# A change to a kernel

A Trainium2 kernel in Tile. Each change is traced through the code before it is run; then its result is given, and at the end why.

## The inputs

The reference program's inputs, by name, type and shape:

~~~text
x: float32 [8, 16, 256, 256]
L0_conv_weights: float32 [3, 3, 16, 8, 16]
L1_conv_base_weight: float32 [16, 16, 9, 9]
L1_conv_spline_weight: float32 [16, 16, 9, 9, 8]
L1_conv_spline_scaler: float32 [16, 16, 9, 9]
L1_conv_bias_weight: float32 [16]
L2_conv_Wq: float32 [256, 256]
L2_conv_bq: float32 [256]
L2_conv_Wk: float32 [256, 256]
L2_conv_bk: float32 [256]
L2_conv_Wv: float32 [256, 256]
L2_conv_bv: float32 [256]
L3_conv_weight: float32 [16, 16, 3, 3]
~~~

## The kernel

This version passes the check below. Parts that the changes do not touch are left out, as marked.

~~~python
import heapq
from contextlib import ExitStack
import numpy as np
import concourse.bass as bass
import concourse.tile as tile
from concourse import mybir
from concourse._compat import with_exitstack
F32 = mybir.dt.float32
AF = mybir.ActivationFunctionType
ALU = mybir.AluOpType
AX = mybir.AxisListType
PSUM = bass.MemoryType.PSUM
DRAM = bass.MemoryType.DRAM
B, C, H, W = 8, 16, 256, 256
P = 128
WP = W + 2
# ... lines 17 to 23 stand in the diff
    hi, lo = p // 16, p % 16
    fold = np.stack([h * 16 + lo[:, None] == np.arange(32)[None, :] for h in range(2)], 1)
    unfold = np.zeros((4, 2, C, 2, 4, P), np.float32)
    for h in range(2):
        for k in range(4):
            unfold[k, h, :, h, k] = np.arange(C)[:, None] == lo[None, :]
    sel = np.stack([16 * g + 8 * h + hi[:, None] == np.arange(32)[None, :] for g in range(2) for h in range(2)], 1)
    spread = np.zeros((4, 2, 2, 8, 2, 2, 8, C), np.float32)
# ... lines 32 to 35 left out
    diff = np.zeros((B, C, C, B), np.float32)
    for i in range(C):
        for a in range(B - 1):
            diff[a, i, i, a] = 1.0
            diff[B - 1, i, i, a] = -1.0
        diff[:, i, i, B - 1] = 1.0 / B
    parts = {
        "pair": 0.5 * (p[:, None] // 2 == p[None, :] // 2),
        "diff": diff.reshape(P, P),
        "fold": fold.reshape(P, 2 * 32),
        "unfold": unfold.reshape(P, 8 * P),
        "sel": sel.reshape(P, 4 * 32),
        "spread": spread.reshape(P, 4 * P),
# ... lines 49 to 61 left out
    at = 0
    cols = []
    for name, a in parts.items():
        a = np.asarray(a, np.float32)
        _CONST[name] = (at, a.shape[1])
        at += a.shape[1]
        cols.append(a)
    return np.ascontiguousarray(np.concatenate(cols, 1))
def _padding():
    z = 1.5 - np.arange(P) % 4
    d = np.abs(np.abs(z) - 2)
# ... lines 73 to 83 stand in the diff
    step = np.float32(-(np.log(10000.0) / n))
    div = np.exp(np.arange(0, n, 2, dtype=np.float32) * step).astype(np.float32)
    ang = (pos * div).astype(np.float32)
    emb = np.zeros((C * n, n), np.float32)
    emb[:, 0::2] = np.sin(ang)
    emb[:, 1::2] = np.cos(ang)
    emb = emb.reshape(C, 2, P, 2, 8, 16)
    return np.ascontiguousarray(emb.transpose(2, 1, 0, 4, 3, 5)).reshape(P, 2, C, n)
def _layout(w0, bw, sw, sc, bias, wq, bq, wk, bk, wv, bv, w3):
    w0 = w0.reshape(3, 3, C, P)
    l0 = np.zeros((2, 2, 4, C, 2, P), np.float32)
# ... lines 95 to 99 left out
    l0 = l0.reshape(2, P, 2 * P).transpose(1, 0, 2)
    sw = sw.transpose(1, 4, 2, 3, 0).reshape(C, 2, 4, 81 * C).transpose(0, 2, 1, 3).reshape(64, 2 * 81 * C)
    sw = np.concatenate([sw, sw])
    sc = np.broadcast_to(sc.transpose(1, 2, 3, 0).reshape(1, C, 1, 81 * C), (2, C, 4, 81 * C)).reshape(P, 81 * C)
    bt = bw.transpose(1, 2, 3, 0).reshape(C, 9, 3, 3, C)
    main = np.zeros((4, C, 9, 3, 2, C), np.float32)
    for ro in range(2):
        for dh in range(3):
            main[ro + dh, :, :, :, ro] = bt[:, :, dh]
    main = np.tile(main.reshape(64, 9 * 96), (2, 1))
    b1 = np.tile(bias, 8).reshape(P, 1)
    qk = np.concatenate([wq.T, wk.T], 1).reshape(2, P, 512).transpose(1, 0, 2)
# ... lines 112 to 123 stand in the diff
    def __init__(self, kind, make):
        self.kind, self.make, self.tile, self.left = kind, make, None, 0
    def __call__(self):
        if self.tile is None:
            self.tile = self.make()
        return self.tile
TIMES = [
    -169.18, -34.09, -135.29, -133.06, -176.05, -184.62, -127.56, -65.38, -81.36, -72.21, -68.03, -394.02,
# ... lines 132 to 141 left out
class _Op:
    __slots__ = ("engine", "us", "run", "lag", "mode", "bufs", "after", "left", "rank")
class _Order:
# ... lines 145 to 148 left out
    def op(self, engine, us, run, reads, writes, lag=0.0, mode=None):
        o = _Op()
        o.engine, o.us, o.run, o.lag, o.mode = engine, us, run, lag, mode
        o.after = []
        before = {}
# ... lines 154 to 156 left out
        for k in writes:
            if k in self.wrote:
                before[self.wrote[k]] = 1
            before.update(dict.fromkeys(self.read.get(k, ())))
        before.pop(o, None)
        for k in reads:
            self.read.setdefault(k, []).append(o)
# ... lines 164 to 166 left out
        for b in before:
            b.after.append(o)
        o.left = len(before)
        o.bufs = list(dict.fromkeys(k[0] for k in [*reads, *writes] if isinstance(k[0], _Buf)))
        for b in o.bufs:
            b.left += 1
        return o
    def run(self, sets):
        ready = []
        for n, ops in enumerate(sets):
            for m, o in enumerate(reversed(ops), 1):
                at = n * self.period + self.times[-m] if n else -1000.0 - m
                o.rank = (at, n, -m)
                if not o.left:
                    heapq.heappush(ready, (o.rank, o))
        while ready:
            held = []
            while True:
                rank, o = heapq.heappop(ready)
                take = {}
                for b in o.bufs:
                    if b.tile is None:
                        take[b.kind] = take.get(b.kind, 0) + 1
                if all(self.free[kind] >= n for kind, n in take.items()):
                    break
                held.append((rank, o))
            for h in held:
                heapq.heappush(ready, h)
            for b in o.bufs:
                if b.tile is None:
# ... lines 197 to 199 left out
            for b in o.bufs:
                b.left -= 1
                self.free[b.kind] += not b.left
            for a in o.after:
# ... lines 204 to 206 left out
class _Net:
    def __init__(self, ctx, tc, d, out):
        self.tc, self.nc, self.d, self.out = tc, tc.nc, d, out
        self.const = ctx.enter_context(tc.tile_pool(name="const", bufs=1))
        self.dram = ctx.enter_context(tc.tile_pool(name="scratch", bufs=1, space=DRAM))
        nc = self.nc
        nc.scalar.preload_act_table_set("natural_log_exp_and_others")
        self.k = {}
        self.constants(self.const, "pair", "diff")
        self.d0 = self.dram.tile([(H + 2) * P * WP + 16], F32, name="d0")
# ... lines 217 to 223 stand in the diff
        at = _CONST[names[0]][0]
        n = sum(_CONST[name][1] for name in names)
        ct = pool.tile([P, n], F32, name=f"ct_{first}")
        self.nc.sync.dma_start(out=ct, in_=self.d["consts"][:, at : at + n])
        for name in names:
            a, w = _CONST[name]
            self.k[name] = ct[:, a - at : a - at + w]
    def rstd(self, pool, var, name):
# ... lines 232 to 234 left out
        nc.vector.tensor_scalar(v, var, EPS, None, ALU.add)
# ... lines 236 to 241 left out
        nc.vector.tensor_scalar(t, t, -0.5, 1.5, ALU.mult, ALU.add)
        nc.vector.tensor_tensor(r, r, t, ALU.mult)
        return r
    def combine(self, pool, psum, avg, mean, var, name):
        nc = self.nc
        n = mean.shape[1]
        ps = psum.tile([P, n], F32, name=f"{name}_pm", tag="gn")
        nc.tensor.matmul(ps, avg, mean, start=True, stop=True)
        m = pool.tile([P, n], F32, name=f"{name}_m")
        nc.vector.tensor_copy(m, ps)
# ... lines 252 to 254 left out
        nc.vector.tensor_tensor(e, e, var, ALU.add)
        ps2 = psum.tile([P, n], F32, name=f"{name}_pv", tag="gn")
        nc.tensor.matmul(ps2, avg, e, start=True, stop=True)
        return m, self.rstd(pool, ps2, name)
    def by_channel(self, pool, psum, m, r, name, sel="same_lo"):
# ... lines 260 to 263 left out
        ps = psum.tile([P, 2, 8], F32, name=f"{name}_pb_{sel}", tag="gn")
        nc.tensor.matmul(ps, self.k[sel], dg, start=True, stop=True)
        out = self.const.tile([P, 2, 8], F32, name=f"{name}_bc_{sel}")
        nc.vector.tensor_copy(out, ps)
        return out
    def stats_bc(self, st, name, sels=("same_lo",)):
        nc, tc = self.nc, self.tc
        pool = self.const
        with tc.tile_pool(name=f"{name}_ps", bufs=1, space=PSUM) as psum:
            mv = pool.tile([P, 2], F32, name=f"{name}_mv")
            nc.vector.bn_aggr(mv, st.rearrange("p n s -> p (n s)"))
            m, r = self.combine(pool, psum, self.k["pair"], mv[:, 0:1], mv[:, 1:2], name)
            return [self.by_channel(pool, psum, m, r, name, sel) for sel in sels]
    def stats0(self):
# ... lines 278 to 280 left out
        with tc.tile_pool(name="s0", bufs=3) as pool, tc.tile_pool(name="s0s", bufs=1) as one:
            st = one.tile([P, n * 8, 6], F32, name="st0")
            for i in range(n):
                t = pool.tile([P, cols], F32, name="xs")
                nc.sync.dma_start(out=t, in_=x[:, i * cols : (i + 1) * cols])
                for j in range(8):
                    nc.vector.bn_stats(st[:, i * 8 + j, :], t[:, j * 512 : (j + 1) * 512])
            with tc.tile_pool(name="g0_ps", bufs=1, space=PSUM) as psum:
                mv = one.tile([P, 2], F32, name="g0_mv")
                nc.vector.bn_aggr(mv, st.rearrange("p n s -> p (n s)"))
                m, r = self.combine(one, psum, self.k["pair"], mv[:, 0:1], mv[:, 1:2], "g0")
                wd = self.const.tile([P, P], F32, name="wd")
                nc.vector.tensor_scalar(wd, self.k["diff"], r, None, ALU.mult)
                pb = psum.tile([P, 1], F32, name="g0_pb", tag="gn")
# ... lines 295 to 298 left out
    def layer0(self, wd, bd, tiles=range(TILES)):
        nc, tc = self.nc, self.tc
        xf = self.d["x"].rearrange("b c h w -> (b c) (h w)")
        last = B - 1
        with ExitStack() as st:
            one = st.enter_context(tc.tile_pool(name="l0_one", bufs=1))
            self.constants(one, "fold", "ident")
            sbuf = st.enter_context(tc.tile_pool(name="l0_sb", bufs=2))
            psum = st.enter_context(tc.tile_pool(name="l0_ps", bufs=1, space=PSUM))
# ... lines 308 to 311 left out
            stats = self.const.tile([P, 2 * TILES, 6], F32, name="st1")
# ... lines 313 to 317 left out
            ROW = P * WP
            ring = []
            for i in range(2):
                t = one.tile([P, 4, WP], F32, name=f"dn{i}")
                nc.vector.memset(t, 0.0)
                ring.append(t)
            for row in (0, H + 1):
                nc.sync.dma_start(
                    out=self.d0[row * ROW : row * ROW + ROW].rearrange("(p w) -> p w", p=P), in_=ring[0][:, 0, :]
                )
                nc.sync.dma_start(
                    out=self.x1[row and 15, :, :, row and 9, row and 1, :].rearrange("b c w -> (b c) w"),
                    in_=ring[0][:, 0, 0:W],
                )
                nc.sync.dma_start(
                    out=self.x1p[:, row and 1, :, row and H // 2, :], in_=ring[0][:, 0, 0:W]
                )
            nc.sync.dma_start(out=self.d0[(H + 2) * ROW :].unsqueeze(0), in_=ring[0][0:1, 0, 0:16])
            places = dict(io=1, kt=2, v=6, sq=2, f=2, ls=2, e=2, rs=2, s=3, pr=2, dd=4)
            banks = dict(x=3, u=2)
            order = _Order({**places, **banks}, 61.05, TIMES)
            def buf(kind, shape, name=None):
                pool = psum if kind in banks else sbuf
                n = {**places, **banks}[kind]
                return _Buf(kind, lambda: pool.tile(shape, F32, name=name or kind, tag=kind, bufs=n))
            def prepare(i, op):
                xs = buf("io", [P, 2, 512], "xs")
                t = ring[i % 2]
                def fetch():
                    nc.sync.dma_start(
                        out=xs().rearrange("p h x -> p (h x)"), in_=xf[:, i * 1024 : i * 1024 + 1024]
                    )
                op("SP", 0.5, fetch, [], [(xs, 0)], lag=6.0)
                ps = buf("x", [P, 2, 512], "pd")
                def products():
                    for h in range(2):
                        nc.tensor.matmul(ps()[:, h], wd, xs()[:, h], start=True, stop=True)
                def move():
                    nc.scalar.activation(
                        t[:, :, 1 : 1 + W], ps().rearrange("p h (r w) -> p (h r) w", w=W), AF.Identity, bias=bd
                    )
                op("PE", 1.75, products, [(xs, 0)], [(ps, 0)], mode="full")
                op("ACT", 1.1, move, [(ps, 0)], [("ring", i % 2)])
                def put():
                    at = (1 + 4 * i) * ROW
                    nc.scalar.dma_start(
                        out=self.d0[at : at + 4 * ROW].rearrange("(r p w) -> p r w", r=4, p=P), in_=t
                    )
                op("ACT", 0.1, put, [("ring", i % 2)], [("d0", i)], lag=8.0)
            def work(i):
                ops = []
                def op(*a, **k):
                    ops.append(order.op(*a, **k))
                if i + 2 < TILES:
                    prepare(i + 2, op)
                kt = [buf("kt", [P, 8 * WP]) for _ in range(2)]
                for h in range(2):
                    for dx in range(2):
                        def fetch(h=h, dx=dx):
                            at = (4 * i + 2 * h) * ROW + dx
                            nc.sync.dma_start(
                                out=kt[h]()[dx * 64 : dx * 64 + 64],
                                in_=self.d0[at : at + 4 * ROW].rearrange("(p f) -> p f", f=8 * WP),
                            )
                        op("SP", 0.5, fetch, [("d0", i), ("d0", i + 2 * h - 1)], [(kt[h], dx)], lag=6.0)
                res = buf("io", [P, 2, 512], "res")
                v = [buf("v", [P, 8, 512]) for _ in range(2)]
                def votes(h, j, g):
                    ps = buf("x", [P, 2, 512], "cv")
                    def products():
                        t = kt[h]().rearrange("p (a w) -> p a w", a=8)
                        for n in range(2):
                            a = 4 * g + 2 * n
                            nc.tensor.matmul(ps()[:, n], w[:, 0, j, :], t[:, a : a + 2, 0:W], start=True, stop=False)
                        for n in range(2):
                            a = 4 * g + 2 * n
                            at = slice(n * 64, n * 64 + 64)
                            nc.tensor.matmul(
                                ps()[:, n], w[at, 1, j, :], t[at, a : a + 2, 2 - n : 2 - n + W], start=False, stop=True
                            )
                    def move():
                        nc.scalar.copy(
                            v[h]()[:, 4 * g : 4 * g + 4, j * W : j * W + W],
                            ps().rearrange("p n (a w) -> p (n a) w", w=W),
                        )
                    op("PE", 3.2, products, [(kt[h], 0), (kt[h], 1)], [(ps, 0), (v[h], "turn")], mode="votes")
                    op("ACT", 1.1, move, [(ps, 0)], [(v[h], g, j)])
# ... lines 405 to 410 left out
                def rows(ap):
                    return ap.rearrange("p (r w) -> p r w", w=W)
                def squash(s, read):
                    n2 = buf("u", [P, P], "n2")
                    f = buf("f", [P, 4, P])
                    for h in range(2):
                        sq = buf("sq", [P, 512])
                        def square(h=h, sq=sq):
                            nc.scalar.activation(rows(sq()), s(h), AF.Square)
                        def add(h=h, sq=sq):
# ... lines 421 to 444 left out
                def factor(f, h, also=()):
                    fb = buf("x", [P, 2, 512], "fb")
                    def products():
                        for b in also:
                            b()
                        for n in range(2):
                            for j in range(2):
                                at = slice(64 * j, 64 * j + 64)
                                nc.tensor.matmul(
                                    fb()[:, j, n * P : n * P + P],
                                    unfold[at, h, 2 * j + n, :],
                                    f()[at, 3],
                                    start=True,
                                    stop=True,
                                )
                    op("PE", 0.6, products, [(f, 3)], [(fb, 0)] + [(b, "taken") for b in also], mode="r64")
                    return fb
                def logits(s, read, f, before):
                    pl = buf("u", [P, 512], "pl")
                    for h in range(2):
# ... lines 465 to 468 left out
                        for g in range(2):
# ... lines 470 to 478 left out
                            def add(h=h, g=g, n=n, pr=pr):
                                for t in range(n):
                                    at = 32 * (0, 2, 1, 3)[t]
# ... lines 482 to 543 left out
                def weighted(rs):
                    s = buf("s", [P, 2, 2, W])
                    for h in range(2):
                        def term(images, h=h):
                            rb = [buf("x", [P, 2, 512], "rb") for _ in images]
                            def products():
                                for pair, r in zip(images, rb):
                                    for n, a in enumerate(pair):
                                        g, j = a // 4, (0, 2, 1, 3)[a % 4]
                                        at = slice(32 * j, 32 * j + 32)
                                        nc.tensor.matmul(
                                            r()[:, n], spread[at, g, h, :], rs()[at], start=True, stop=True
                                        )
# ... lines 557 to 568 left out
                        def add(out, a, b, us):
# ... lines 570 to 602 left out
                for h in range(2):
# ... lines 604 to 606 left out
                    def add(h=h):
# ... lines 608 to 630 left out
            first = []
# ... lines 632 to 636 left out
    def layer1(self, bc, bc4, images=range(B), strips=range(16)):
        nc, tc = self.nc, self.tc
        with ExitStack() as st:
            one = st.enter_context(tc.tile_pool(name="l1_one", bufs=1))
# ... lines 641 to 643 left out
            psum = st.enter_context(tc.tile_pool(name="l1_ps", bufs=1, space=PSUM))
# ... lines 645 to 671 left out
            stats = one.tile([P, 8, 16, 6], F32, name="st2")
            bases_ps = [psum.tile([P, 2, W], F32, name=f"ps1_{i}") for i in range(2)]
            bufs = dict(xr=3, d=3, a=3, e=3, res=4, rs=4, y=2, sq=3)
            def make(kind, shape):
                return (psum if kind == "sq" else sbuf).tile(shape, F32, name=f"{kind}1", tag=kind, bufs=bufs[kind])
            images, strips = list(images), list(strips)
            todo = [(b, j) for b in images for j in strips]
            assert len(strips) % 2 == 0
            xrs, raws, ress, parts, to_square = {}, {}, {}, {}, {}
            rows = lambda ap: ap.rearrange("p (m w) -> p m w", w=W)
# ... lines 682 to 707 left out
            def groups(n):
# ... lines 709 to 725 left out
            def square(n):
                if to_square[n]:
                    part, q, scale = to_square[n].pop(0)
# ... lines 729 to 742 left out
            def right(n):
                b, j = todo[n]
                t = ring[n % 3]
                for (p, m), part in zip(groups(n), parts.pop(n)):
# ... lines 747 to 749 left out
                    if end is not None:
                        for kind in range(2):
                            row = t[:, kind, p, 1 : 1 + W]
# ... lines 753 to 756 left out
            def silu(n):
                b, j = todo[n]
                for k, raw in enumerate(raws.pop(n)):
# ... lines 760 to 763 left out
                    if j == 15 * k:
                        row = s[:, k, 1 : 1 + W]
# ... lines 766 to 771 left out
            def products(i, kind, q):
                j = todo[i][1]
                cur = ring[i % 3]
                both = cur[:, kind, 0:8].rearrange("p (k m) w -> p k m w", k=2)
                for dx in range(3):
                    lhs = tw[:, kind, q, dx].rearrange("p r o -> p (r o)")
                    cols = slice(dx, dx + W)
                    start = not (q or kind or dx or i % 2)
                    stop = bool(i % 2 and q and kind and dx == 2)
                    for n in range(4):
                        if n + q < 4:
                            mm(i, n, None, lhs, both[:, :, n + q, cols], start, stop)
                        else:
                            mm(i, n, 0, lhs, cur[:, kind, 4, cols], stop=stop)
                            last = cur[:, kind, 8] if j == 15 else ring[(i + 1) % 3][:, kind, 0]
                            mm(i, n, 1, lhs, last[:, cols], stop=stop)
            def silu_products(i):
                for dx in range(3):
                    for n in range(4):
                        for k in (i, i + 1):
                            half = n // 2 ^ k % 2
                            at = slice(64 * half, 64 * half + 64)
                            src = sring[k % 2 * 2 + n % 2]
                            mm(
                                k, n, None, wm[at, dx], src[at, :, dx : dx + W], bool(k % 2 and not dx), dx == 2 and not k % 2
                            )
            def evict(n):
                b, j = todo[n]
                ps, res = bases_ps[n % 2], ress.pop(n)
                y = make("y", [P, 16, 2, 16])
                for k in range(2):
                    nc.vector.scalar_tensor_tensor(
                        y[:, :, k],
                        ps[:, k].rearrange("p (n j) -> p n j", j=16),
                        b1,
                        res[:, k].rearrange("p (n j) -> p n j", j=16),
                        ALU.add,
                        ALU.add,
                    )
                nc.vector.bn_stats(stats[:, b, j, :], y.rearrange("p n k j -> p (n k j)"))
# ... lines 812 to 815 left out
                if j == 15:
                    nc.vector.bn_aggr(self.mv2[:, :, b], stats[:, b].rearrange("p n s -> p (n s)"))
            def edges(i):
                for kind in range(2):
                    for col in (0, WP - 1):
# ... lines 821 to 824 left out
            N = len(todo)
            with tc.manual_schedule():
                at1, at2 = (ring[i].rearrange("p k m w -> p (k m w)") for i in (1, 2))
                sw, sc, main = at2[:, :2592], at2[:, 2592:3888], at1[:, :864]
                ws = one.tile([P, 2, 3, 3, C], F32, name="ws")
                wf = ws.rearrange("p k h w o -> p (k h w o)")
# ... lines 831 to 843 left out
                for k in range(2):
                    part = sw[:, k * 1296 : k * 1296 + 1296]
                    (nc.vector, nc.gpsimd)[k].tensor_tensor(part, part, sc, ALU.mult)
                ps, pm = (t.rearrange("p k w -> p (k w)") for t in bases_ps)
                for k in range(2):
                    for m in range(9):
                        nc.tensor.matmul(
                            ps[:, k * 144 : k * 144 + 144],
# ... lines 852 to 860 left out
                for n in range(N + 3):
                    if n < N:
                        cubes(n)
                    if n == 0:
                        nc.vector.tensor_copy(wf, ps[:, :288])
# ... lines 866 to 868 left out
                        for k in range(2):
                            for q in range(2):
                                for h in range(2):
                                    for ro in range(2):
                                        dh = 2 * q + h - ro
                                        if 0 <= dh < 3:
                                            lanes = slice(64 * h, 64 * h + 64)
                                            nc.vector.tensor_copy(tw[lanes, k, q, :, ro, :], ws[lanes, k, dh])
# ... lines 877 to 892 left out
                    steps = self.ahead1(n, N, images, bases_ps)
                    if 1 <= n <= N:
                        for kind, q in ((0, 0), (1, 0), (0, 1), (1, 1)):
                            if (kind, q) == (1, 1) and steps and steps[0][0] == "PE":
                                steps.pop(0)[2]()
                            products(n - 1, kind, q)
                        for step in steps:
                            step[2]()
# ... lines 901 to 905 left out
    def ahead1(self, n, N, images, ps):
# ... lines 907 to 911 left out
        if 0 <= k < 8 and N > 32:
            self.patch(images[0], k % 2, k // 2 * 4, 4)
        if k == 0:
            at = iter([ps[(n + m) % 2].rearrange("p k w -> p (k w)") for m in (0, 1, 4)])
            self.bc2, self.steps = self.stats2_steps(self.small, "g2a", lambda: lambda t=next(at): t)
        slots = ((0, 2), (2, 4), (4, 5), (5, 7), (7, 9))
        return self.steps[slice(*slots[k])] if 0 <= k < len(slots) else []
    def norm_steps(self, pool, name, bank, avg, mean, var):
        nc = self.nc
        n = mean.shape[1]
        m, e, v, r, t = (pool.tile([P, n], F32, name=f"{name}_{k}") for k in "mevrt")
        p, q = bank(), bank()
        def center():
# ... lines 925 to 927 left out
            nc.vector.tensor_tensor(e, e, var, ALU.add)
# ... lines 929 to 931 left out
        def polish():
            nc.vector.tensor_tensor(t, r, r, ALU.mult)
            nc.vector.tensor_tensor(t, t, v, ALU.mult)
            nc.vector.tensor_scalar(t, t, -0.5, 1.5, ALU.mult, ALU.add)
            nc.vector.tensor_tensor(r, r, t, ALU.mult)
        return (m, r), [
            ("PE", 0.6, lambda: nc.tensor.matmul(p()[:, :n], avg, mean, start=True, stop=True), [p]),
            ("DVE", 0.8, center, [p]),
            ("PE", 0.6, lambda: nc.tensor.matmul(q()[:, :n], avg, e, start=True, stop=True), [q]),
            ("DVE", 0.2, lambda: nc.vector.tensor_scalar(v, q()[:, :n], EPS, None, ALU.add), [q]),
# ... lines 942 to 944 left out
    def stats2_steps(self, pool, name, bank):
# ... lines 946 to 951 left out
        def turn():
            for i, t in enumerate((m, r)):
# ... lines 954 to 959 left out
        return out, steps + [
            ("DVE", 0.6, turn, []),
            (
                "PE",
# ... lines 964 to 971 left out
    def stats3_steps(self, pool, name, bank):
        nc = self.nc
        mv = self.st3[1]
        e, own, dg, out, nm, bias = (
            pool.tile([P, n], F32, name=f"{name}_{k}")
            for k, n in dict(e3=P, own=2, dg=16, bc=16, nm=8, bias=8).items()
# ... lines 978 to 981 left out
        def about():
            nc.vector.tensor_tensor(e, mv[:, 0], p()[:, :P], ALU.subtract)
            nc.vector.tensor_tensor(e, e, e, ALU.mult)
            nc.vector.tensor_tensor(e, e, mv[:, 1], ALU.add)
        def columns():
            for i, a in enumerate((mv[:, 0], e)):
                nc.tensor.matmul(q()[:, i : i + 1], a, self.k["mean"][:, 0:1], start=True, stop=True)
        def turn():
            nc.vector.tensor_scalar(dg[:, 0], self.k["hi8"], m, None, ALU.mult)
            nc.vector.tensor_scalar(dg[:, 1], self.k["hi8"], r, None, ALU.mult)
        def shift():
            nc.vector.tensor_copy(out, u()[:, :16].rearrange("p (i b) -> p i b", i=2))
            nc.vector.tensor_tensor(nm, out[:, 0], out[:, 1], ALU.mult)
# ... lines 995 to 1002 stand in the diff
            ("PE", 1.2, columns, [q]),
            ("DVE", 0.2, lambda: nc.vector.tensor_copy(own, q()[:, :2]), [q]),
            *steps,
            ("DVE", 0.5, turn, []),
            (
                "PE",
                0.6,
# ... lines 1010 to 1015 left out
            ("PE", 1.1, sums, [z]),
            ("DVE", 0.2, lambda: nc.vector.tensor_copy(bias, z()[:, :8]), [z]),
        ]
    def early2(self, pool):
        self.w2 = {
            name: pool.tile(shape, F32, name=f"w2_{name}")
            for name, shape in dict(qk=[P, 2, 512], v=[P, 2, 256], bqk=[P, 512], b2v=[P, 2]).items()
        }
        self.pt = [pool.tile([P, 2, C, 8, 32], F32, name="pt0")]
        self.emb0 = pool.tile([P, 2, 256], F32, name="emb0")
        self.mv2 = pool.tile([P, 2, 8], F32, name="mv2")
        self.nc.vector.memset(self.mv2, 0.0)
        self.small = pool
# ... lines 1029 to 1035 stand in the diff
        self.nc.sync.dma_start(
            out=self.pt[b % 2][:, half, c : c + n].rearrange("p c r f -> p (c r) f"),
            in_=self.x2[b][c : c + n, :, 8 * half : 8 * half + 8].rearrange("c r h n k j -> (h n) (c r) (k j)"),
        )
    def layer2(self, images=range(B), channels=range(C)):
        nc, tc = self.nc, self.tc
        images = list(images)
        with ExitStack() as st:
            self.tpool = st.enter_context(tc.tile_pool(name="l2_t", bufs=2))
            one = st.enter_context(tc.tile_pool(name="l2_one", bufs=1))
            load = st.enter_context(tc.tile_pool(name="l2_load", bufs=2))
            mid = st.enter_context(tc.tile_pool(name="l2_mid", bufs=2))
            wqk, wv, bqk, bv = (self.w2[name] for name in ("qk", "v", "bqk", "b2v"))
            self.pt.append(one.tile([P, 2, C, 8, 32], F32, name="pt1"))
            emb = one.tile([P, 2, C, 256], F32, name="emb")
            first = load.tile([P, 8, 16, 2, 16], F32, name="res2")
            nc.sync.dma_start(out=emb[:, :, 1:4], in_=self.d["emb"][:, :, 1:4])
            nc.sync.dma_start(
                out=first.rearrange("p c n k j -> p c (n k j)"),
                in_=self.x2[images[0]][0:8].rearrange("c r h n k j -> (r h) c (n k j)"),
            )
            nc.sync.dma_start(out=emb[:, :, 4:C], in_=self.d["emb"][:, :, 4:C])
            psum = st.enter_context(tc.tile_pool(name="l2_ps", bufs=2, space=PSUM))
            stats = self.st3
            def bank():
                t = []
                def get():
                    if not t:
                        t.append(psum.tile([P, 512], F32, name="pb2", tag="po"))
                    return t[0]
                return get
            def patches(b):
                pt = self.pt[b % 2]
                for half in range(2):
                    self.patch(b, half, 0, C)
                return pt
            def rows(b, c):
                res = load.tile([P, 8, 16, 2, 16], F32, name="res2")
                nc.sync.dma_start(
                    out=res.rearrange("p c n k j -> p c (n k j)"),
# ... lines 1076 to 1084 stand in the diff
                    after = images[n + 1] if n + 1 < len(images) else None
# ... lines 1086 to 1093 stand in the diff
                            ress[after, 0] = rows(after, 0)
                        if c == 2 and n == 1:
                            last, steps = self.stats2_steps(self.small, "g2b", bank)
                            for _, _, run, _ in steps:
                                run()
                        if c == 0 and after is None:
                            self.bc3 = self.stats3(bank, "g3a")
                        if c == 6 and after is None:
                            self.first3(images[0])
# ... lines 1103 to 1115 stand in the diff
            run()
        return out
    def attend(self, mid, psum, b, c, pt, res, emb, wqk, wv, bqk, bv, bc, stats):
        nc = self.nc
        t = self.tpool.tile([P, 2, 8, 32], F32, name="t")
        nc.vector.tensor_scalar(
            t, pt[:, :, c], bc[:, 0, b, c : c + 1], bc[:, 1, b, c : c + 1], ALU.subtract, ALU.mult
        )
        t = t.rearrange("p h r f -> p h (r f)")
        nc.gpsimd.tensor_tensor(t, t, emb, ALU.add)
        qk = mid.tile([P, 2, 512], F32, name="qk")
        for k in range(2):
            ps = psum.tile([P, 512], F32, name="pqk")
            for n in range(2):
                nc.tensor.matmul(ps, t[:, n, k * P : (k + 1) * P], wqk[:, n, :], start=n == 0, stop=n == 1)
            nc.vector.tensor_tensor(qk[:, k, :], ps, bqk, ALU.add)
        pv = psum.tile([P, 2, 256], F32, name="pv")
        vt = mid.tile([P, 2, 2, 8, 2, 8], F32, name="vt")
# ... lines 1134 to 1136 left out
        for k in range(2):
            src = pv[:, k].rearrange("p (r i o s) -> p o s i r", r=8, i=2, o=2)
            for o in range(2):
                nc.scalar.activation(vt[:, k, o], src[:, o], AF.Identity, bias=bv[:, k : k + 1])
        ps = psum.tile([P, 2, 256], F32, name="psc")
        for k in range(2):
            for n in range(2):
                nc.tensor.matmul(
                    ps[:, k],
                    qk[:, n, 256 + k * P : 256 + (k + 1) * P],
                    qk[:, n, 0:256],
                    start=n == 0,
                    stop=n == 1,
                )
        a = mid.tile([P, 2, 256], F32, name="a")
        nc.scalar.activation(a, ps, AF.Sigmoid, scale=1.0 / 16.0)
        po = psum.tile([P, 2, 256], F32, name="po")
        for o in range(2):
            for k in range(2):
# ... lines 1156 to 1275 stand in the diff
    st = net.layer0(*net.stats0())
    late = ctx.enter_context(tc.tile_pool(name="late", bufs=1))
    net.constants(late, "ident", "ident3")
    net.early2(ctx.enter_context(tc.tile_pool(name="l2_early", bufs=1)))
    net.layer1(*net.stats_bc(st, "g1", ("same_lo", "same_c4")))
    net.early3(ctx.enter_context(tc.tile_pool(name="l3_early", bufs=1)))
    net.layer2()
# ... lines 1283 to 1318 left out
def kernel(**inputs):
# ... lines 1320 to 1326 left out
    out = nc.dram_tensor("out_0_dram", (B, C, H, W), F32, kind="ExternalOutput").ap()
# ... lines 1328 to 1331 left out
~~~

## The check

Each version is built for the chip and then run in the instruction-level simulator with its race detector on. The run must end, and the outputs must be finite and agree with the reference within bounds. A version can fail by a data race, a semaphore race, a deadlock, NaN or inf, wrong values, a read of memory that it has not written, or a refusal by the build. The simulator fills memory that was never written with NaN and refuses most reads of bytes that still belong to an earlier tile. Tile gives a tile its slot at its first write; tiles of one tag take their slots in the order in which the code first writes them, while other ready work may be reordered; a deadlock over slots is found when the kernel is built. The race detector takes semaphore waits and drains, with what follows from them, as order. Queue order serves between TensorE's matmuls and transposes, except in the row-tile case below; on another engine it does not order a compute instruction's write after an earlier compute instruction's read, whatever the distance. It also counts as data races, when nothing orders them, two engines on one PSUM bank and 32-partition quadrant, reads included; two matmuls from different row tiles of one tiling mode into one bank and quadrant; and two Pool instructions in which different Q7 cores both read or both write the same 16 partitions, the cores being counted from each operand's start partition. A wait on an engine's compute instruction covers its earlier compute instructions. Most reads of SBUF or PSUM bytes last written under another tensor's name are refused, padding included.

## Change 1, to the kernel above

~~~diff
--- before.py
+++ after.py
@@ -17,7 +17,6 @@
 GRID_H = 0.4
 EPS = 1e-5
 TILES = H // 4
-R3 = 6
 _CONST = {}
 def _consts():
     p = np.arange(P)
@@ -73,11 +72,11 @@
     v = np.maximum(2 - d, 0) ** 3 - 4 * np.maximum(1 - d, 0) ** 3
     return np.stack([v, v * (z > 0)], 1)
 def _ident3():
-    a = np.zeros((R3 + 2, C, 3, R3 // 2, C, 2), np.float32)
+    a = np.zeros((4, 2, C, 3, 2, C, 2), np.float32)
     for c in range(C):
-        for r in range(R3):
-            a[r + 1, c, 1, r // 2, c, r % 2] = 1.0
-    return a.reshape(P, 3 * C * R3)
+        for ro in range(2):
+            a[:, 1 - ro, c, 1, ro, c, ro] = 1.0
+    return a.reshape(P, 3 * 2 * 32)
 def _embedding():
     n = 256
     pos = np.arange(C * n, dtype=np.float32)[:, None]
@@ -112,12 +111,15 @@
     v = wv.T.reshape(2, P, 256).transpose(1, 0, 2)
     bqk = np.broadcast_to(np.concatenate([bq, bk]), (P, 512))
     b2v = bv.reshape(2, P).T
-    l3 = np.zeros((R3 + 2, C, 3, R3 // 2, C, 2), np.float32)
-    for dh in range(3):
-        for dw in range(3):
-            for ro in range(R3):
-                l3[ro + dh, :, dw, ro // 2, :, ro % 2] = w3[:, :, 2 - dh, 2 - dw].T
-    l3 = l3.reshape(P, 3 * C * R3)
+    l3 = np.zeros((4, 2, C, 3, 2, C, 2), np.float32)
+    for q in range(2):
+        for r in range(2):
+            for ro in range(2):
+                dh = 2 * q + r - ro
+                if 0 <= dh < 3:
+                    for dw in range(3):
+                        l3[:, r, :, dw, q, :, ro] = w3[:, :, 2 - dh, 2 - dw].T
+    l3 = l3.reshape(P, 3 * 2 * 32)
     made = dict(l0=l0, sw=sw, sc=sc, main=main, b1=b1, qk=qk, v=v, bqk=bqk, b2v=b2v, l3=l3)
     return {k: np.ascontiguousarray(a, np.float32) for k, a in made.items()}
 class _Buf:
@@ -217,7 +219,7 @@
         self.x1 = self.dram.tile([16, B, C, 10, 2, W], F32, name="x1")
         self.x1p = self.dram.tile([B, 2, C, H // 2 + 1, W], F32, name="x1p")
         self.x2 = [self.dram.tile([C, 8, 16, 16, 2, 16], F32, name=f"x2_{b}") for b in range(B)]
-        self.x3 = [self.dram.tile([H + 4, C, W], F32, name=f"x3_{b}") for b in range(B)]
+        self.x3 = [self.dram.tile([8, C, 16, 2, WP], F32, name=f"x3_{b}") for b in range(B)]
     def constants(self, pool, first, last=None):
         names = list(_CONST)
         names = names[names.index(first) : names.index(last or first) + 1]
@@ -995,8 +997,11 @@
             nc.vector.tensor_scalar(nm, nm, -1.0, None, ALU.mult)
         def sums():
             for q in range(4):
-                for dw in range(3):
-                    nc.tensor.matmul(z()[32 * q : 32 * q + 32, :8], self.w3[:, dw, 0], nm, start=dw == 0, stop=dw == 2)
+                at = slice(32 * q, 32 * q + 32)
+                for k in range(6):
+                    nc.tensor.matmul(
+                        z()[at, :8], self.w3[at, k // 2, k % 2], nm[at], start=k == 0, stop=k == 5
+                    )
         return (out, bias), [
             ("PE", 0.8, lambda: nc.tensor.matmul(p()[:, :P], self.k["mean"], mv[:, 0], start=True, stop=True), [p]),
             ("DVE", 0.9, about, [p]),
@@ -1029,7 +1034,7 @@
     def early3(self, pool):
         self.st3 = pool.tile([P, P, 6], F32, name="st3"), pool.tile([P, 2, P], F32, name="mv3")
         self.nc.vector.memset(self.st3[1], 0.0)
-        self.w3 = pool.tile([P, 3, R3 // 2, 32], F32, name="w3")
+        self.w3 = pool.tile([P, 3, 2, 32], F32, name="w3")
         self.nc.sync.dma_start(out=self.w3.rearrange("p d t m -> p (d t m)"), in_=self.d["l3"])
         self.small = pool
     def patch(self, b, half, c, n):
@@ -1076,9 +1081,6 @@
                     in_=self.x2[b][c : c + 8].rearrange("c r h n k j -> (r h) c (n k j)"),
                 )
                 return res
-            def wrap(b):
-                nc.sync.dma_start(out=self.x3[b][0:1], in_=self.x3[b][H : H + 1])
-                nc.sync.dma_start(out=self.x3[b][H + 1 : H + 4], in_=self.x3[b][1:4])
             pts, ress = {images[0]: self.pt[images[0] % 2]}, {(images[0], 0): first}
             with tc.manual_schedule(engines={mybir.EngineType.SP}):
                 for n, b in enumerate(images):
@@ -1086,8 +1088,6 @@
                     for c in channels:
                         if c == 1:
                             ress[b, 1] = rows(b, 8)
-                        if c == 2 and n:
-                            wrap(images[n - 1])
                         if c == 3 and after is not None:
                             pts[after] = patches(after)
                         if c == 9 and after is not None:
@@ -1103,13 +1103,10 @@
                         bc = self.bc2 if after is not None else last
                         e = self.emb0 if c == 0 else emb[:, :, c]
                         self.attend(mid, psum, b, c, pts[b], ress[b, c // 8], e, wqk, wv, bqk, bv, bc, stats)
-                self.wrap = lambda: wrap(images[-1])
     def first3(self, b):
-        self.x3s = {}
-        at = self.pt[0].rearrange("p h c r f -> p (h c r f)")
-        for i, n in enumerate((R3 // 2, 0)):
-            xs = at[:, i * 4096 : i * 4096 + 11 * WP].rearrange("p (g w) -> p g w", w=WP)
-            self.x3s[n] = self.fetch3(b, n, xs)
+        xs = self.pt[0].rearrange("p h c r f -> p (h c r f)")[:, : 24 * WP].rearrange("p (g w) -> p g w", w=WP)
+        self.fetch3(b, 0, 24, xs)
+        self.x3s = xs
     def stats3(self, bank, name):
         out, steps = self.stats3_steps(self.small, name, bank)
         for _, _, run, _ in steps:
@@ -1156,120 +1153,129 @@
                 nc.tensor.matmul(
                     po[:, o], vt[:, k, o].rearrange("p s i r -> p (s i r)"), a[:, k, :], start=k == 0, stop=k == 1
                 )
-        y = mid.tile([P, 2, 16, 16], F32, name="y2", bufs=3)
+        y = mid.tile([P, 2, WP], F32, name="y2", bufs=3)
+        rows = y[:, :, 1 : 1 + W]
         nc.vector.tensor_tensor(
-            y,
+            rows.rearrange("p o (n j) -> p o n j", j=16),
             po.rearrange("p o (n j) -> p o n j", j=16),
             res[:, c % 8].rearrange("p n k j -> p k n j"),
             ALU.add,
         )
-        y = y.rearrange("p o n j -> p o (n j)")
         i = b * C + c
-        nc.vector.bn_stats(stats[0][:, i, :], y.rearrange("p o w -> p (o w)"))
+        nc.vector.bn_stats(stats[0][:, i, :], rows)
         nc.vector.bn_aggr(stats[1][:, :, i], stats[0][:, i])
-        rows = self.x3[b][1 : 1 + H, c].rearrange("(h k r) w -> k r h w", k=2, r=8)
-        for k in range(2):
-            nc.sync.dma_start(out=rows[k], in_=y[:, k])
-    def fetch3(self, b, n, xs):
-        nc = self.nc
-        G = 11
-        g0, k = n * G, min(G, -(-H // R3) - n * G)
-        at = self.x3[b][g0 * R3, 0]
-        nc.sync.dma_start(
-            out=xs[:, :k, 1 : 1 + W],
-            in_=bass.AP(tensor=at.tensor, offset=at.offset, ap=[[W, P], [R3 * C * W, k], [1, W]]),
-        )
-        nc.gpsimd.tensor_copy(xs[:, :k, 0:1], xs[:, :k, W : W + 1])
-        nc.gpsimd.tensor_copy(xs[:, :k, WP - 1 : WP], xs[:, :k, 1:2])
-        return xs
+        nc.gpsimd.tensor_copy(y[:, :, 0:1], y[:, :, W : W + 1])
+        nc.gpsimd.tensor_copy(y[:, :, WP - 1 : WP], y[:, :, 1:2])
+        nc.sync.dma_start(out=self.x3[b][:, c].rearrange("r h k w -> r h (k w)"), in_=y.rearrange("p k w -> p (k w)"))
+    def fetch3(self, b, g, n, xs):
+        rows = self.x3[b].rearrange("r c h k w -> (r c) (h k w)")
+        at = xs.rearrange("p g w -> p (g w)")
+        for k in range(g, g + n, 8):
+            m = min(8, g + n - k)
+            if k < 32:
+                self.nc.sync.dma_start(
+                    out=at[:, (k - g) * WP : (k - g + m) * WP], in_=rows[:, k * WP : (k + m) * WP]
+                )
+            else:
+                self.nc.sync.dma_start(out=at[0:32, (k - g) * WP : (k - g + 1) * WP], in_=rows[0:32, 0:WP])
     def layer3(self, images=range(B)):
         nc, tc = self.nc, self.tc
-        groups, G, T = -(-H // R3), 11, R3 // 2
         with ExitStack() as st:
-            io = st.enter_context(tc.tile_pool(name="l3_io", bufs=4))
-            psum = st.enter_context(tc.tile_pool(name="l3_ps", bufs=6, space=PSUM))
-            w = self.w3
+            io = st.enter_context(tc.tile_pool(name="l3_io", bufs=2))
+            psum = st.enter_context(tc.tile_pool(name="l3_ps", bufs=8, space=PSUM))
             stat = dict.fromkeys(images, self.bc3)
             def bank():
                 t = []
                 def get():
                     if not t:
-                        t.append(psum.tile([P, 512], F32, name="p3b", tag="p3b", bufs=1))
+                        t.append(psum.tile([P, 512], F32, name="p3"))
                     return t[0]
                 return get
-            def fetch(b, n):
-                return self.fetch3(b, n, io.tile([P, G, WP], F32, name="x3s", bufs=8))
+            def fetch(b):
+                xs = io.tile([P, 33, WP], F32, name="x3s", bufs=3)
+                self.fetch3(b, 0, 33, xs)
+                return lambda k, g: xs[32 * k : 32 * k + 32, g : g + 2]
             def weights(b):
-                ws = io.tile([P, 3, T, 32], F32, name="ws3", bufs=2)
+                ws = io.tile([P, 3, 2, 32], F32, name="ws3")
                 nc.vector.scalar_tensor_tensor(
                     ws.rearrange("p d t m -> p (d t m)"),
-                    w.rearrange("p d t m -> p (d t m)"),
+                    self.w3.rearrange("p d t m -> p (d t m)"),
                     stat[b][0][:, 1, b : b + 1],
                     self.k["ident3"],
                     ALU.mult,
                     ALU.add,
                 )
                 return ws
-            def step(b, s, ws, xs):
-                work = [(t, s, xs[s]) for t in range(T)] + [(s, T, xs[T])]
-                n = [min(G, -(-(H - 2 * t) // R3) - q * G) for t, q, _ in work]
-                y = io.tile([P, G, W], F32, name="y3", bufs=3)
-                for g in range(0, max(n), 2):
-                    ps = psum.tile([P, 2, W], F32, name="p3s")
-                    size = [min(2, k - g) for k in n]
-                    for dw in range(3):
-                        for q, (t, _, x) in enumerate(work):
-                            if size[q] > 0:
-                                nc.tensor.matmul(
-                                    ps[32 * q : 32 * q + 32, : size[q]],
-                                    ws[:, dw, t],
-                                    x[:, g : g + size[q], dw : dw + W],
-                                    start=dw == 0,
-                                    stop=dw == 2,
-                                    skip_group_check=True,
-                                )
-                    if todo:
-                        todo.pop(0)[2]()
-                    for parts, k in self.alike(size):
-                        if k > 0:
-                            nc.vector.tensor_scalar(
-                                y[parts, g : g + k], ps[parts, :k], stat[b][1][parts, b : b + 1], None, ALU.add
+            def products(s, q, ws, xs, ps):
+                for dw in range(3):
+                    for j in range(4):
+                        k = (j + q) % 4
+                        for c in range(4):
+                            g = 8 * s + 2 * c + (j + q) // 4
+                            nc.tensor.matmul(
+                                ps[j][32 * c : 32 * c + 32].rearrange("p (g w) -> p g w", w=W),
+                                ws[32 * k : 32 * k + 32, dw, q],
+                                xs(k, g)[:, :, dw : dw + W],
+                                start=q == 0 and dw == 0,
+                                stop=q == 1 and dw == 2,
+                                skip_group_check=True,
                             )
-                for q, (t, quarter, _) in enumerate(work):
-                    yq = y[32 * q : 32 * q + 32].rearrange("(o r) g w -> r o g w", r=2)
-                    for r in range(2):
-                        at = self.out[b, 0, quarter * G * R3 + 2 * t + r]
-                        nc.scalar.dma_start(
-                            out=bass.AP(
-                                tensor=at.tensor, offset=at.offset, ap=[[H * W, C], [R3 * W, n[q]], [1, W]]
-                            ),
-                            in_=yq[r, :, : n[q]],
-                        )
+            def finish(b, s, ps):
+                y = io.tile([P, 2, 4, W], F32, name="y3", bufs=3)
+                bias = stat[b][1][:, b : b + 1]
+                for j in range(4):
+                    src = ps[j].rearrange("p (g w) -> p g w", w=W)
+                    if j % 2:
+                        nc.vector.tensor_scalar(y[:, :, j], src, bias, None, ALU.add)
+                    else:
+                        nc.scalar.activation(y[:, :, j], src, AF.Identity, bias=bias)
+                for c in range(4):
+                    for ro in range(2):
+                        row = 64 * s + 16 * c + 1 + ro
+                        n = 8 if row + 14 < H else 7
+                        yc = y[32 * c : 32 * c + 32].rearrange("(o r) g j w -> r o (g j) w", r=2)[ro]
+                        for first, m, at in ((0, n, row),) if n == 8 else ((0, 7, row), (7, 1, 0)):
+                            to = self.out[b, 0, at]
+                            (nc.scalar if c % 2 else nc.sync).dma_start(
+                                out=bass.AP(tensor=to.tensor, offset=to.offset, ap=[[H * W, C], [2 * W, m], [1, W]]),
+                                in_=yc[:, first : first + m],
+                            )
             images = list(images)
-            order = (T, 0, 1, 2)
-            xs = {(images[0], n): self.x3s.get(n) or fetch(images[0], n) for n in order}
-            self.wrap()
+            rest = io.tile([P, 9, WP], F32, name="x3r", bufs=1)
+            self.fetch3(images[0], 24, 9, rest)
+            edge = io.tile([P, 3, WP], F32, name="x3e", bufs=1)
+            nc.sync.dma_start(
+                out=edge, in_=self.x3[images[0]].rearrange("r c h k w -> (r c) (h k) w")[:, 23:26]
+            )
+            def first(k, g):
+                part = slice(32 * k, 32 * k + 32)
+                if g + 2 <= 24:
+                    return self.x3s[part, g : g + 2]
+                return edge[part, g - 23 : g - 21] if g == 23 else rest[part, g - 24 : g - 22]
+            xs = {images[0]: first}
             ws = weights(images[0])
             stat[images[-1]], todo = self.stats3_steps(self.small, "g3b", bank)
             with tc.manual_schedule():
-                for b, after in zip(images, [*images[1:], None]):
-                    for s in range(T):
-                        if after is not None:
-                            for n in order[: s + 2] if s == 0 else order[s + 1 : s + 2]:
-                                xs[after, n] = fetch(after, n)
-                        if s == 2 and after is not None:
-                            ws_after = weights(after)
-                        step(b, s, ws, {n: xs[b, n] for n in order})
-                    if after is not None:
+                for b in images[1:3]:
+                    xs[b] = fetch(b)
+                for n, b in enumerate(images):
+                    for s in (0, 2):
+                        ps = [[psum.tile([P, 512], F32, name="p3") for _ in range(4)] for _ in range(2)]
+                        for q in range(2):
+                            for k in range(2):
+                                products(s + k, q, ws, xs[b], ps[k])
+                                if q:
+                                    finish(b, s + k, ps[k])
+                        if todo:
+                            todo.pop(0)[2]()
+                        while todo and todo[0][0] != "PE":
+                            todo.pop(0)[2]()
+                        if s == 0 and n + 1 < len(images):
+                            if n and n + 2 < len(images):
+                                xs[images[n + 2]] = fetch(images[n + 2])
+                            ws_after = weights(images[n + 1])
+                    if n + 1 < len(images):
                         ws = ws_after
-    @staticmethod
-    def alike(sizes):
-        out, at = [], 0
-        for n in range(1, len(sizes) + 1):
-            if n == len(sizes) or sizes[n] != sizes[at]:
-                out.append((slice(32 * at, 32 * n), sizes[at]))
-                at = n
-        return out
 @with_exitstack
 def net_kernel(ctx: ExitStack, tc: tile.TileContext, d: dict, out: bass.AP):
     net = _Net(ctx, tc, d, out)
~~~

### Trace

1. Hunks in order.
- `R3` removed.
- `_ident3`, `l3`: new shape (4,2,C,3,2,C,2), 192 columns; partition = (k, r, c), column = (dw, q, o, ro).
- `x3[b]`: DRAM [8, C, 16, 2, WP].
- `sums`: four groups, operands `w3[at]`, `nm[at]`, output `z()[at, :8]`, one PSUM tile.
- `w3`: [P,3,2,32].
- `wrap` and its calls removed.
- `first3`: 24 rows into `pt[0]`.
- `attend`: `y2` becomes [P,2,WP]; `bn_stats` on `rows`; two Pool edge copies; one store.
- `fetch3`, `layer3`: new loads, tag `p3` with 8 bufs, row-tiled and column-tiled `products`, `finish` on ACT and DVE, tiles `x3r`, `x3e`, `x3s`.

2. Do the `sums` matmuls change their row tile? Before: `self.w3[:, dw, 0], nm`, all 128 partitions, so one row tile, with only the output quadrant moving. After: `nc.tensor.matmul(z()[at, :8], self.w3[at, k // 2, k % 2], nm[at], ...)` with `at = slice(32 * q, 32 * q + 32)`. The Trainium skill, "TensorE: Matmul & The Clock Gate", takes the row position from the operands' start partition and the column position from the output's. So q=0 is tile (0,0), q=1 (32,32), q=2 (64,64), q=3 (96,96): four row tiles, one bank `z`, columns 0:8. The check counts row tiles meeting in one bank and quadrant. Each row tile here writes its own quadrant, so no pair shares both. The Trainium skill, "PSUM — Partial Sum Buffer", quotes the vendor rule as per bank, while its measured collision is per bank × quadrant; this remains a risk only if the coarser form is applied. `start=k == 0` clears bits only in its own quadrant. The six terms cover dw 0..2 and q 0..1, all nine taps for each ro.

3. Do `products` put two row tiles into one bank and quadrant? Output `ps[j][32c:32c+32]`, row tile `k = (j + q) % 4`. For q=0, bank j receives row tile j, `start` at dw=0. For q=1, bank j receives row tile (j+1)%4, accumulating in the same four quadrants. Bank 0, quadrant 0: row tile 0 at q=0, row tile 32 at q=1. Both are 32×32 tiles, one tiling mode. Issue sequence: `products(s,0,ps[0])`, `products(s+1,0,ps[1])`, `products(s,1,ps[0])`, `products(s+1,1,ps[1])`; 48 matmuls lie between the two visits, but the check grants no queue order across row tiles. Order must come from a wait or an explicit drain, for example an instruction of another engine that waits on the q=0 matmuls of `ps[0]` and is waited on by the q=1 matmuls. `finish` runs only under `if q:`. First trip, b=0, s=0: the q=1 matmuls read `ws` and `xs`, produced by DVE and DMA before the q=0 matmuls; nothing reads `ps[0]` in between. `finish(b, s, ps[0])` precedes `products(s+1, 1, ps[1])` in program text, yet those matmuls need nothing from it. The only remaining source is a TensorE-to-TensorE semaphore, and Tile gives two TensorE instructions queue order only. The printed lines hold no wait or drain there. The pair is unordered on the first trip and on every later one.

4. Is `x3[b]` fully written before it is read? `y` columns 1..256 come from the DVE add, column 0 and 257 from the Pool copies; the store moves 2·258 = 516 elements per partition to `x3[b][:, c]`, (r h) = 128 partitions. All 16 channels fill the tensor. Each Pool copy starts both operands at partition 0, so every core keeps its 16 partitions. The second copy reads column 1, which DVE wrote. Closed by `y[:, :, 1:2]` as a tracked read.

5. Is `bn_stats(stats[0][:, i, :], rows)` sound? The input is now a strided [P,2,256] view, 512 elements, and the output 6 values. Before, it was flattened to one dim of 512. Whether a two-row input still yields one record of 6 or is refused, the Trainium skill does not say. This stays open as a possible refusal or wrong statistic.

6. Row mapping. From the old store, row = 16h + 8k + r. Slot g = 2h + k holds image row 8g + r on partitions (r, c); quadrant k holds rows 8g+2k, 8g+2k+1. Output bank j, column group c, half g': q=0 reads rows 8G+2j, +1 with G = 8s+2c+g'; q=1 reads the next two, crossing to slot G+1 for j=3 through `(j + q) // 4`. Centre row = 8G+2j+1+ro = 64s+16c+1+ro + 2(4g'+j). `finish` writes from `row = 64s+16c+1+ro` with step 2W over `(g j)`: equal. Last: s=3, c=3, ro=0: row 241..255, n=8; ro=1: 242+14 = 256, split into 7 rows and row 0. The identity sits at r=1,q=0 for ro=0 and r=0,q=1 for ro=1, the centre tap in both. Indices agree.

7. Is slot 32 read where unwritten? `fetch3(b,0,33)`: k = 0,8,16,24 load 8 slots, k=32 loads `at[0:32]` only. The largest g is 24+6+1 = 31, reading slots 31:33, only for j=3, q=1, so k=0, partitions 0:32. With q=0, g ≤ 30 reads up to slot 31. For image 0: `rest` holds 24..31 and slot 32 at index 8; g=31 gives `rest[7:9]`; g=23 gives `edge[0:2]`, slots 23, 24. `first3` uses 24·258 = 6192 of 8192 elements of `pt[0]`, which belongs to image 6, finished when image 7 reaches c=6. No unwritten byte is read.

8. Slots of `p3`. Each s-trip takes 8 of 8 banks, all released by `finish`. Then one PE step of `todo` takes a bank, and the `while` pops the following non-PE steps, the first of which reads it. For p: `about` follows directly; for `columns`, the copy to `own`; for the norm steps, `center` and the EPS add; for `sums`, the copy to `bias`. Each bank is released before the next trip needs its eighth slot. Six PE steps finish by image 2, s=2; `weights(images[7])` is traced at n=6. In `finish`, ACT takes banks 0 and 2, DVE banks 1 and 3. `x3s` with 3 bufs holds images 1, 2, 3 at n=1; the fetch for 4 comes at n=2, s=0, after image 1 is done. No cycle appears.

9. Space per partition: `x3s` 3·33·258·4 = 102168 B, `x3r` 9288, `x3e` 3096, `y3` 3·8192 = 24576, `ws3` 1536; about 140.7 KB. The old set held 8·11352 + 3·11264 + weights, about 127 KB. The resident total depends on left-out lines and cannot be formed.

10. Weighing. The open points are the `bn_stats` operand, the SBUF total and the per-bank reading of `sums`; none is shown to fail by the printed lines. The pair in step 3 is certain on every schedule unless the builder adds a wait between TensorE instructions, and the 48-matmul spacing does not count as order. The forecast is a data race on a `p3` bank at the first `products(s + k, 1, ...)`.

Verdict before the run: it fails with a data race (chance of passing: 30 in 100).

### Result

The version failed with a data race.

~~~text
PsumBankConflict: PSUM bank conflict (core 0): PE WRITE(p3_43410) and the earlier PE WRITE(p3_43410) both use PSUM bank 0, partitions 0-31, and nothing orders them: the earlier instruction is PE instruction #20455 and engine PE is only synchronized with PE instructions through #20422. PSUM collision: two Tensor Engine matmuls from different row tiles (stationary operands at SBUF partitions 0 and 32, tiling mode 32x32) write the same PSUM bank quadrant (partitions 0-31 and 0-31) without ordering. The PE array runs different row tiles of one tiling mode concurrently; on trn2 this is NRT error 1004 (PSUM_COLLISION) at 4 or more fp32 columns per matmul and silently wrong sums at 1-2 columns.
Prior Instruction I-43450 :  PE Matmult out=[dt.float32@p3_43410_set:[[512, 32], [1, 512]]] in=[dt.float32@pt0_23238_set+2:[[8192, 32], [258, 2], [1, 256]], dt.float32@ws3_43383_set+128:[[192, 32], [1, 32]]] start_tensor_calc=False stop_tensor_calc=False tile_size=(32, 32) tile_position=(0, 0) 
Current Instruction I-43514 :  PE Matmult out=[dt.float32@p3_43410_set:[[512, 32], [1, 512]]] in=[dt.float32@pt0_23238_set+262144:[[8192, 32], [258, 2], [1, 256]], dt.float32@ws3_43383_set+6176:[[192, 32], [1, 32]]] start_tensor_calc=False stop_tensor_calc=False tile_size=(32, 32) tile_position=(32, 0) 
~~~

## Trying a fix

Step 3 found this: I-43450 at tile (0, 0), then I-43514 at (32, 0), both write p3_43410, partitions 0-31, unordered past #20422. A repair must make each bank's `q == 1` matmuls wait on another engine's read that waited on its `q == 0` matmuls, keeping the PSUM accumulation.

~~~diff
--- before.py
+++ after.py
@@ -1218,5 +1218,5 @@
                                 xs(k, g)[:, :, dw : dw + W],
                                 start=q == 0 and dw == 0,
-                                stop=q == 1 and dw == 2,
+                                stop=dw == 2,
                                 skip_group_check=True,
                             )
@@ -1267,4 +1267,8 @@
                                 if q:
                                     finish(b, s + k, ps[k])
+                                else:
+                                    mark = io.tile([P, 4], F32, name="p3m")
+                                    for j in range(4):
+                                        nc.vector.tensor_copy(mark[:, j : j + 1], ps[k][j][:, 0:1])
                         if todo:
                             todo.pop(0)[2]()
~~~

Each `tensor_copy` reads column 0 on all 128 partitions, so it waits for row tile j in every quadrant, and row tile (j+1)%4 waits for it. Without a new `start` the written-bits stay set and q=1 adds. Risks: a refusal to accumulate after `stop`, the few bytes of `p3m`, or a later fault that the race hid. No slot is held longer in a cycle, so passing is likely. Chance of passing: 80 in 100.

The patched version passed the check.

The run confirms that four `tensor_copy` reads per tile set, with `stop=dw == 2`, pass the check; the patched version was not run on a chip. It cures the fault by semaphore order and keeps accumulation in PSUM. It gives up TensorE's free run from q=0 into q=1, since each bank now waits for VectorE. The try's "must" was too strict: the pair needs an order, and a read by another engine is one way to get it. A wait on the `q == 0` matmuls' own semaphore, or a drain, between them would also count as order. The values copied into `p3m` are never used; the copies serve only to make the waits. No other printed place needs the same mend.

## Why change 1 failed

The deciding rule comes from the message and from the Trainium skill, "PSUM — Partial Sum Buffer": software must synchronise different row tiles of one tiling mode that write one bank and quadrant. The earlier `layer3` used full 128-partition operands, one row tile, where queue order served.

On a chip such a collision gives error 1004 when the writes overlap in time. Whether they do so 63 matmuls apart was not run.

The trace in hindsight. Step 3 decided it and holds. Its 48 counts the call between the two visits; the named instructions have 63 matmuls between them, 15 left in their own call and those 48.

The patched version keeps `sums`, the two-row `bn_stats` operand and the SBUF tiles, and it passed. So the doubts of steps 2 and 5 did not matter for the check, and the total of step 9 fits. The per-bank reading in step 2 remains a question for a chip. Step 8 rested partly on left-out lines of the statistics steps, but both versions were built, and a deadlock over slots is found at the build. Step 3 relied on builder behaviour for TensorE pairs, which the message confirms.

To carry over. When matmuls are split into row tiles, list for each PSUM bank and quadrant the operand start partitions of all matmuls that write it, in one accumulation group or in several. Wherever the row tile changes within one tiling mode, look for a semaphore wait or a drain that orders the two writes, directly or through another engine, because queue order and distance do not count.
